# A change to a kernel

A Trainium2 kernel in raw Bass. Each change is traced through the code before it is run; then its result is given, and at the end why.

## The inputs

From the reference program:

~~~python
kernel_name = 'mk_dlrm_tower_d1_rec_r8_8ceab6'
~~~

The reference program's inputs, by name, type and shape:

~~~text
dense_ctx: float32 [512, 16]
ids: int32 [512, 27]
tbl_0: float32 [1250, 128]
tbl_1: float32 [1250, 128]
tbl_2: float32 [1000, 128]
tbl_3: float32 [1000, 128]
tbl_4: float32 [125000, 128]
tbl_5: float32 [12500, 128]
tbl_6: float32 [1000, 128]
tbl_7: float32 [1000, 128]
tbl_8: float32 [1250, 128]
tbl_9: float32 [12500, 128]
tbl_10: float32 [1000, 128]
tbl_11: float32 [1000, 128]
tbl_12: float32 [12500, 128]
tbl_13: float32 [1250, 128]
tbl_14: float32 [12500, 128]
tbl_15: float32 [1000, 128]
tbl_16: float32 [12500, 128]
tbl_17: float32 [12500, 128]
tbl_18: float32 [1000, 128]
tbl_19: float32 [1250, 128]
tbl_20: float32 [1250, 128]
tbl_21: float32 [1000, 128]
tbl_22: float32 [12500, 128]
tbl_23: float32 [1250, 128]
tbl_24: float32 [12500, 128]
tbl_25: float32 [1000, 128]
tbl_26: float32 [1250, 128]
W_top1: float32 [367, 512]
b_top1: float32 [512]
W_top2: float32 [512, 256]
b_top2: float32 [256]
W_top3: float32 [256, 1]
~~~

## The kernel

This version passes the check below.

~~~python
import numpy as np
TABLE_ROWS = [1250, 1250, 1000, 1000, 125000, 12500, 1000, 1000, 1250, 12500, 1000, 1000, 12500, 1250,
              12500, 1000, 12500, 12500, 1000, 1250, 1250, 1000, 12500, 1250, 12500, 1000, 1250]
FEATURES = len(TABLE_ROWS)
BATCH, EMBED, DENSE, HID1, HID2 = 512, 128, 16, 512, 256
PICKED_ROWS = 1000
PICKED = [f for f, rows in enumerate(TABLE_ROWS) if rows == PICKED_ROWS]
FETCHED = [f for f in range(FEATURES) if f not in PICKED]
SLOTS = FETCHED + PICKED
PICKS = len(PICKED)
QUAD = 32
GROUP = 32
GROUPS = BATCH // GROUP
PER_FETCH = 128 // GROUP
FETCHES = len(FETCHED) // PER_FETCH
WIDE = len(FETCHED) - 1
FETCHED_COLS = GROUPS * FETCHES + BATCH // 128
TILE = 128
TILES = BATCH // TILE
GROUPS_PER_TILE = TILE // GROUP
SET = 4
SETS = GROUP // SET
QUAD_COLS = [(1, 8), (8, 15), (15, 21), (21, FEATURES)]
STEPS = max(b - a for a, b in QUAD_COLS)
FREE_QUADS = [c for c, (a, b) in enumerate(QUAD_COLS) if b - a < STEPS]
DENSE_QUAD, DENSE_STEP = 3, STEPS - 1
PE_ORDER = """p0 p1 p2 t0 p3 t1 p4 t2 p5 t3 p6 t4 p7 t5 p8 t6 p9 t7 d0 d1 d2 d3 t8 d4 u0 d5 v0 t9 d6 x0 d7 y0
             t10 d8 u1 t11 d9 v1 t12 d10 x1 d11 y1 t13 d12 u2 t14 d13 v2 t15 d14 x2 d15 y2 z3""".split()
OUT_ORDER = """p0 p1 p2 p3 t0 p4 t1 p5 t2 p6 t3 p7 t4 p8 t5 p9 t6 q9 t7 d0 d1 d2 d3 t8 d4 u0 d5 v0 t9 d6 x0 d7 y0
             t10 d8 u1 t11 d9 v1 t12 d10 x1 d11 y1 t13 d12 u2 t14 d13 v2 t15 d14 x2 d15 y2 z3""".split()
TURNS_AMONG_PICKS = 8
PICK_K = 125
PICK_CHUNKS = PICKED_ROWS // PICK_K
DVE_CHUNKS = PICK_CHUNKS - 1
CHUNKS1, CHUNKS2 = HID1 // 128, HID2 // 128
RAW_RING = 8
TABLE_RING = 3
ONEHOT_RING = 12
def build(nc, table, fetch_ids, pick_ids, pick_tables, dense, w1, b1, w2, b2, w3, y):
    import concourse.bass as bass
    from concourse import mybir
    from contextlib import ExitStack
    F32, F32R, I32 = mybir.dt.float32, mybir.dt.float32r, mybir.dt.int32
    ALU, ACT = mybir.AluOpType, mybir.ActivationFunctionType
    ctx = ExitStack()
    with ctx:
        def sb(name, shape, dt=F32):
            return ctx.enter_context(nc.sbuf_tensor(name, shape, dt))
        def pb(name, shape):
            return ctx.enter_context(nc.psum_tensor(name, shape, F32))
        def sem(name):
            return ctx.enter_context(nc.semaphore(name))
        ids_sb = sb("ids_sb", [128, 2 * FETCHED_COLS + PICK_CHUNKS], I32)
        rows_sb = sb("rows_sb", [128, FETCHED_COLS], I32)
        raw = sb("raw", [128, RAW_RING, FETCHES, EMBED])
        wide_raw = sb("wide_raw", [128, TILES, EMBED])
        pick_ids_sb = sb("pick_ids_sb", [128, PICKS, BATCH], I32)
        pick_rows_sb = sb("pick_rows_sb", [128, PICK_CHUNKS])
        tab = sb("tab", [128, TABLE_RING, PICK_CHUNKS * EMBED])
        tab_hi = sb("tab_hi", [128, TABLE_RING, PICK_CHUNKS * EMBED], F32R)
        tab_lo = sb("tab_lo", [128, TABLE_RING, PICK_CHUNKS * EMBED], F32R)
        onehot = sb("onehot", [128, ONEHOT_RING, BATCH], F32R)
        distance = sb("distance", [128, BATCH])
        emb = sb("emb", [128, BATCH, QUAD])
        dots = sb("dots", [128, STEPS, TILES, SET, TILE // SET])
        w1_sb = sb("w1_sb", [128, STEPS, HID1])
        w2_sb = sb("w2_sb", [128, CHUNKS1, HID2])
        w3_sb = sb("w3_sb", [128, CHUNKS2])
        b1_sb = sb("b1_sb", [128, CHUNKS1])
        b2_sb = sb("b2_sb", [128, CHUNKS2])
        ident = sb("ident", [128, 128])
        zero = sb("zero", [128, 1, 1])
        h1 = sb("h1", [128, CHUNKS1, TILE])
        h2 = sb("h2", [128, CHUNKS2, TILE])
        y_sb = sb("y_sb", [1, BATCH])
        turn_ps = pb("turn_ps", [128, 2, 512])
        dots_ps = pb("dots_ps", [128, 4, 512])
        acc_ps = pb("acc_ps", [128, 2, 512])
        ids_in = sem("ids_in")
        rows_ready = sem("rows_ready")
        zero_ready = sem("zero_ready")
        ident_ready = sem("ident_ready")
        last_raw_in = sem("last_raw_in")
        wide_in = [sem(f"wide_in{n}") for n in range(TILES)]
        raw_in = [sem(f"raw_in{r}") for r in range(RAW_RING)]
        pick_rows_ready = sem("pick_rows_ready")
        pick_ids_in = [sem(f"pick_ids_in{n}") for n in range(PICKS)]
        tab_in = [sem(f"tab_in{r}") for r in range(TABLE_RING)]
        hi_ready = sem("hi_ready")
        lo_ready = sem("lo_ready")
        onehot_ready = sem("onehot_ready")
        distance_ready = sem("distance_ready")
        last_onehot_ready = sem("last_onehot_ready")
        onehot_used = sem("onehot_used")
        pick_out = sem("pick_out")
        turned_a = sem("turned_a")
        turned_b = sem("turned_b")
        turn_out_a = sem("turn_out_a")
        turn_out_b = sem("turn_out_b")
        pad_zero = sem("pad_zero")
        free_zero = sem("free_zero")
        dense_in = sem("dense_in")
        w1_in = sem("w1_in")
        w23_in = sem("w23_in")
        dotted = sem("dotted")
        dots_out_act = sem("dots_out_act")
        dots_out_dve = sem("dots_out_dve")
        layer1_a = sem("layer1_a")
        layer1_b = sem("layer1_b")
        h1_a = sem("h1_a")
        h1_b = sem("h1_b")
        layer2_a = sem("layer2_a")
        layer2_b = sem("layer2_b")
        h2_a = sem("h2_a")
        h2_b = sem("h2_b")
        layer3_done = sem("layer3_done")
        y_ready = sem("y_ready")
        y_written = sem("y_written")
        FIRST_FETCHES = 2
        WIDE_AT = 128 * (FETCHES - FIRST_FETCHES)
        DOTS_OUTS = SET // 2
        kinds = {"p": "pick", "q": "last_pick", "t": "turn", "d": "dots", "u": "layer1_first", "v": "layer1_second",
                 "x": "layer2", "y": "layer3", "z": "last_tile"}
        pe_order, out_order = ([(kinds[x[0]], int(x[1:])) for x in order] for order in (PE_ORDER, OUT_ORDER))
        def last_h1_ps(m):
            return (acc_ps, turn_ps)[m // 2][:, m % 2, 0:TILE]
        def turn_out(engine_copy, g, bank):
            a, b = (0, FIRST_FETCHES) if bank == 0 else (FIRST_FETCHES, FETCHES)
            src = turn_ps[:, bank, 0:(b - a) * 128].rearrange("p (k s f) -> p k s f", s=GROUP, f=PER_FETCH)
            dst = emb[:, g * GROUP:(g + 1) * GROUP, PER_FETCH * a:PER_FETCH * b].rearrange("p s (k f) -> p k s f", f=PER_FETCH)
            return engine_copy(dst, src)
        def wide_out(engine_copy, n):
            return engine_copy(emb[:, n * TILE:(n + 1) * TILE, WIDE], turn_ps[:, 1, WIDE_AT:WIDE_AT + TILE])
        def dots_out(engine_copy, g, samples, out):
            tile, at = g // GROUPS_PER_TILE, SETS * (g % GROUPS_PER_TILE)
            for s in samples:
                for c, (j0, j1) in enumerate(QUAD_COLS):
                    src = dots_ps[QUAD * s:QUAD * (s + 1), g % 4, 0:SETS * FEATURES].rearrange("p (q j) -> p j q", j=FEATURES)[:, j0:j1, :]
                    dst = dots[QUAD * c:QUAD * (c + 1), 0:j1 - j0, tile, s, at:at + SETS]
                    last = engine_copy(dst, src)
                last.then_inc(out, 1)
        def load_table(queue, n):
            rows = pick_tables[n].rearrange("(p c) d -> p (c d)", c=PICK_CHUNKS)
            queue.dma_start(tab[0:120, n % TABLE_RING, :], rows[0:120, :]).then_inc(tab_in[n % TABLE_RING], 16)
            queue.dma_start(tab[120:PICK_K, n % TABLE_RING, :], rows[120:PICK_K, :]).then_inc(tab_in[n % TABLE_RING], 16)
        block = ctx.enter_context(nc.Block())
        @block.sync
        def _(sp):
            sp.dma_start(ids_sb[:, :], fetch_ids).then_inc(ids_in, 16)
            for n in range(PICKS):
                sp.dma_start(pick_ids_sb[:, n, :], pick_ids[n:n + 1, :].broadcast_to([128, BATCH])).then_inc(pick_ids_in[n], 16)
                if n >= TABLE_RING:
                    sp.wait_ge(lo_ready, n - TABLE_RING + 1)
                    sp.wait_ge(hi_ready, n - TABLE_RING + 1)
                load_table(sp, n)
                if n == PICKS - 1:
                    sp.dma_start(w1_sb[:, :, :], w1).then_inc(w1_in, 16)
            sp.dma_start(w2_sb[:, :, :], w2.rearrange("(c p) n -> p c n", p=128)).then_inc(w23_in, 16)
            sp.dma_start(w3_sb[:, :], w3).then_inc(w23_in, 16)
            sp.dma_start(b1_sb[:, :], b1).then_inc(w23_in, 16)
            sp.dma_start(b2_sb[:, :], b2).then_inc(w23_in, 16)
            sp.wait_ge(free_zero, len(FREE_QUADS))
            sp.dma_start(dots[DENSE_QUAD * QUAD:DENSE_QUAD * QUAD + DENSE, DENSE_STEP, :, :, :].rearrange("p n s q -> p (n s q)"), dense).then_inc(dense_in, 16)
            sp.wait_ge(y_ready, TILES)
            sp.dma_start(y, y_sb[:, :]).then_inc(y_written, 16)
            sp.wait_ge(y_written, 16)
        @block.gpsimd
        def _(pool):
            nc.gpsimd.memset(zero[:, :, :], 0.0).then_inc(zero_ready, 1)
            pool.wait_ge(zero_ready, 1)
            nc.gpsimd.memset(ident[:, :], 0.0).then_inc(ident_ready, 1)
            pool.wait_ge(ident_ready, 1)
            nc.gpsimd.affine_select(out=ident[:, :], in_=ident[:, :], compare_op=ALU.not_equal, fill=1.0, base=0,
                                    pattern=[[-1, 128]], channel_multiplier=1).then_inc(ident_ready, 1)
            pool.wait_ge(ident_ready, 2)
            for i, c in enumerate(FREE_QUADS):
                if i >= 1:
                    pool.wait_ge(free_zero, i)
                k0, k1 = QUAD_COLS[c]
                nc.gpsimd.memset(dots[QUAD * c:QUAD * (c + 1), k1 - k0:STEPS, :, :, :], 0.0).then_inc(free_zero, 1)
            pool.wait_ge(rows_ready, 1)
            for g in range(GROUPS):
                if g >= RAW_RING:
                    pool.wait_ge(turned_b, g - RAW_RING + 1)
                if g % GROUPS_PER_TILE == 0:
                    n = g // GROUPS_PER_TILE
                    pool.indirect_dma_start(wide_raw[:, n, :], None, table,
                                            bass.IndirectOffsetOnAxis(rows_sb[:, GROUPS * FETCHES + n:GROUPS * FETCHES + n + 1], 0)).then_inc(
                                                wide_in[n], 16)
                for k in range(FETCHES):
                    at = g * FETCHES + k
                    pool.indirect_dma_start(raw[:, g % RAW_RING, k, :], None, table,
                                            bass.IndirectOffsetOnAxis(rows_sb[:, at:at + 1], 0)).then_inc(
                                                last_raw_in if at == GROUPS * FETCHES - 1 else raw_in[g % RAW_RING], 16)
        @block.vector
        def _(dve):
            def dve_relu(dst, src, bias):
                return nc.vector.tensor_scalar(dst, src, bias, 0.0, ALU.add, ALU.max)
            def low_half(n):
                dve.wait_ge(hi_ready, n + 1)
                dve.wait_ge(tab_in[n % TABLE_RING], 32 * (n // TABLE_RING + 1))
                if n >= TABLE_RING:
                    dve.wait_ge(onehot_used, PICK_CHUNKS * (n - TABLE_RING + 1))
                nc.vector.tensor_tensor(tab_lo[0:PICK_K, n % TABLE_RING, :], tab[0:PICK_K, n % TABLE_RING, :],
                                        tab_hi[0:PICK_K, n % TABLE_RING, :].bitcast(F32), ALU.subtract).then_inc(lo_ready, 1)
            dve.wait_ge(ids_in, 16)
            fetched = FETCHED_COLS
            nc.vector.tensor_tensor(rows_sb[:, :], ids_sb[:, 0:fetched], ids_sb[:, fetched:2 * fetched], ALU.add).then_inc(rows_ready, 1)
            nc.vector.tensor_copy(pick_rows_sb[:, :], ids_sb[:, 2 * fetched:2 * fetched + PICK_CHUNKS]).then_inc(pick_rows_ready, 1)
            dve.wait_ge(pick_rows_ready, 1)
            for kind, n in out_order:
                if kind == "pick":
                    dve.wait_ge(pick_ids_in[n], 16)
                    for c in range(DVE_CHUNKS):
                        if n >= 1 and c == 1:
                            low_half(n)
                        at = n * PICK_CHUNKS + c
                        if at >= ONEHOT_RING:
                            dve.wait_ge(onehot_used, at - ONEHOT_RING + 1)
                        nc.vector.tensor_scalar(onehot[0:PICK_K, at % ONEHOT_RING, :], pick_ids_sb[0:PICK_K, n, :],
                                                pick_rows_sb[0:PICK_K, c:c + 1], None, ALU.is_equal).then_inc(onehot_ready, 1)
                    if n == 0:
                        low_half(n)
                elif kind == "turn" and n >= TURNS_AMONG_PICKS:
                    dve.wait_ge(turned_b, n + 1)
                    if n % GROUPS_PER_TILE == 0:
                        wide_out(nc.vector.tensor_copy, n // GROUPS_PER_TILE)
                    turn_out(nc.vector.tensor_copy, n, 1).then_inc(turn_out_b, 1)
                elif kind == "dots":
                    dve.wait_ge(dotted, n + 1)
                    dots_out(nc.vector.tensor_copy, n, (2, 3), dots_out_dve)
                elif kind == "layer1_second":
                    if n == 0:
                        dve.wait_ge(w23_in, 64)
                    if n >= 1:
                        dve.wait_ge(layer2_b, n)
                    dve.wait_ge(layer1_b, n + 1)
                    for m in (2, 3):
                        last = dve_relu(h1[:, m, :], acc_ps[:, 1, 128 * (m - 2):128 * (m - 1)], b1_sb[:, m:m + 1])
                    last.then_inc(h1_b, 1)
                elif kind == "layer2":
                    if n >= 1:
                        dve.wait_ge(layer3_done, n)
                    dve.wait_ge(layer2_b, n + 1)
                    dve_relu(h2[:, 1, :], acc_ps[:, 1, 0:TILE], b2_sb[:, 1:2]).then_inc(h2_b, 1)
                elif kind == "last_tile":
                    dve.wait_ge(layer2_b, n)
                    for i, m in enumerate((1, 3)):
                        dve.wait_ge(layer1_b, n + 1 + i)
                        dve_relu(h1[:, m, :], last_h1_ps(m), b1_sb[:, m:m + 1]).then_inc(h1_b, 1)
                    dve.wait_ge(layer3_done, n)
                    dve.wait_ge(layer2_b, n + 1)
                    dve_relu(h2[:, 1, :], dots_ps[:, 1, 0:TILE], b2_sb[:, 1:2]).then_inc(h2_b, 1)
        @block.scalar
        def _(act):
            def act_relu(dst, src, bias):
                return nc.scalar.activation(dst, src, ACT.Relu, bias=bias)
            def y_out_of_psum(n):
                act.wait_ge(layer3_done, n + 1)
                nc.scalar.copy(y_sb[:, n * TILE:(n + 1) * TILE].rearrange("p (q s) -> p s q", s=SET),
                               acc_ps[0:1, 0, 0:TILE].rearrange("p (s q) -> p s q", s=SET)).then_inc(y_ready, 1)
            def high_half(n):
                act.wait_ge(tab_in[n % TABLE_RING], 32 * (n // TABLE_RING + 1))
                if n >= TABLE_RING:
                    act.wait_ge(onehot_used, PICK_CHUNKS * (n - TABLE_RING + 1))
                nc.scalar.copy(tab_hi[0:PICK_K, n % TABLE_RING, :], tab[0:PICK_K, n % TABLE_RING, :]).then_inc(hi_ready, 1)
            def id_distance(n):
                act.wait_ge(pick_ids_in[n], 16)
                if n >= 1:
                    act.wait_ge(last_onehot_ready, n)
                nc.scalar.activation(distance[0:PICK_K, :], pick_ids_sb[0:PICK_K, n, :], ACT.Abs, scale=-1.0,
                                     bias=pick_rows_sb[0:PICK_K, DVE_CHUNKS:PICK_CHUNKS]).then_inc(distance_ready, 1)
            def last_onehot(n):
                at = n * PICK_CHUNKS + DVE_CHUNKS
                if at >= ONEHOT_RING:
                    act.wait_ge(onehot_used, at - ONEHOT_RING + 1)
                act.wait_ge(distance_ready, n + 1)
                nc.scalar.activation(onehot[0:PICK_K, at % ONEHOT_RING, :], distance[0:PICK_K, :], ACT.Relu, scale=-1.0,
                                     bias=1.0).then_inc(last_onehot_ready, 1)
            def pick_out_of_psum(n):
                act.wait_ge(onehot_used, PICK_CHUNKS * (n + 1))
                nc.scalar.copy(emb[:, :, len(FETCHED) + n], acc_ps[:, n % 2, :]).then_inc(pick_out, 1)
            act.wait_ge(zero_ready, 1)
            nc.scalar.copy(emb[:, :, FEATURES:QUAD], zero.broadcast_to([128, BATCH, QUAD - FEATURES])).then_inc(pad_zero, 1)
            for kind, n in out_order:
                if kind == "pick":
                    if n == 0:
                        act.wait_ge(pick_rows_ready, 1)
                        id_distance(0)
                    if n >= 1 and n + 1 < PICKS:
                        high_half(n + 1)
                    last_onehot(n)
                    if n == 0:
                        high_half(0)
                        high_half(1)
                    else:
                        pick_out_of_psum(n - 1)
                    if n + 1 < PICKS:
                        id_distance(n + 1)
                elif kind == "last_pick":
                    pick_out_of_psum(n)
                elif kind == "turn":
                    act.wait_ge(turned_a, n + 1)
                    turn_out(nc.scalar.copy, n, 0).then_inc(turn_out_a, 1)
                    if n < TURNS_AMONG_PICKS:
                        act.wait_ge(turned_b, n + 1)
                        if n % GROUPS_PER_TILE == 0:
                            wide_out(nc.scalar.copy, n // GROUPS_PER_TILE)
                        turn_out(nc.scalar.copy, n, 1).then_inc(turn_out_b, 1)
                elif kind == "dots":
                    act.wait_ge(dotted, n + 1)
                    dots_out(nc.scalar.copy, n, (0, 1), dots_out_act)
                elif kind == "layer1_first":
                    if n == 0:
                        act.wait_ge(w23_in, 64)
                    if n >= 1:
                        act.wait_ge(layer2_b, n)
                    act.wait_ge(layer1_a, n + 1)
                    for m in (0, 1):
                        last = act_relu(h1[:, m, :], acc_ps[:, 0, 128 * m:128 * (m + 1)], b1_sb[:, m:m + 1])
                    last.then_inc(h1_a, 1)
                elif kind == "layer2":
                    if n >= 1:
                        act.wait_ge(layer3_done, n)
                    act.wait_ge(layer2_a, n + 1)
                    act_relu(h2[:, 0, :], acc_ps[:, 0, 0:TILE], b2_sb[:, 0:1]).then_inc(h2_a, 1)
                elif kind == "layer3":
                    y_out_of_psum(n)
                elif kind == "last_tile":
                    act.wait_ge(layer2_b, n)
                    for i, m in enumerate((0, 2)):
                        act.wait_ge(layer1_a, n + 1 + i)
                        act_relu(h1[:, m, :], last_h1_ps(m), b1_sb[:, m:m + 1]).then_inc(h1_a, 1)
                    act.wait_ge(layer3_done, n)
                    act.wait_ge(layer2_a, n + 1)
                    act_relu(h2[:, 0, :], dots_ps[:, 0, 0:TILE], b2_sb[:, 0:1]).then_inc(h2_a, 1)
                    y_out_of_psum(n)
        @block.tensor
        def _(pe):
            def layer1(n, m, out):
                for t in range(STEPS):
                    last = nc.tensor.matmul(out, w1_sb[:, t, 128 * m:128 * (m + 1)], dots[:, t, n, :, :].rearrange("p s q -> p (s q)"),
                                            start=t == 0, stop=t == STEPS - 1)
                return last
            def layer2(k, m, out):
                return nc.tensor.matmul(out, w2_sb[:, k, 128 * m:128 * (m + 1)], h1[:, k, :], start=k == 0, stop=k == CHUNKS1 - 1)
            def layer3(n):
                for k in range(CHUNKS2):
                    pe.wait_ge((h2_a, h2_b)[k], n + 1)
                    last = nc.tensor.matmul(acc_ps[0:1, 0, 0:TILE], w3_sb[:, k:k + 1], h2[:, k, :], start=k == 0, stop=k == CHUNKS2 - 1)
                last.then_inc(layer3_done, 1)
            def tile_dots_out(n):
                pe.wait_ge(dots_out_act, DOTS_OUTS * GROUPS_PER_TILE * (n + 1))
                pe.wait_ge(dots_out_dve, DOTS_OUTS * GROUPS_PER_TILE * (n + 1))
                if n >= 1:
                    pe.wait_ge(y_ready, n)
                    pe.wait_ge(h2_b, n)
            def keep_warm(products):
                for _ in range(products):
                    nc.tensor.matmul(turn_ps[:, 1, 0:128], ident[:, :], ident[:, :], start=True, stop=True)
            pe.wait_ge(ident_ready, 2)
            keep_warm(11)
            for kind, n in pe_order:
                if kind == "pick":
                    pe.wait_ge(hi_ready, n + 1)
                    if n >= 1:
                        pe.wait_ge(lo_ready, n + 1)
                    if n >= 2:
                        pe.wait_ge(pick_out, n - 1)
                    passes = [[(tab_hi, c)] for c in range(PICK_CHUNKS)] + [[(tab_lo, c)] for c in range(PICK_CHUNKS)]
                    if n >= 1:
                        passes = [[(tab_hi, c), (tab_lo, c)] for c in range(PICK_CHUNKS)]
                    for products in passes:
                        for part, c in products:
                            if part is tab_hi:
                                if c < DVE_CHUNKS:
                                    pe.wait_ge(onehot_ready, n * DVE_CHUNKS + c + 1)
                                else:
                                    pe.wait_ge(last_onehot_ready, n + 1)
                            elif n == 0 and c == 0:
                                pe.wait_ge(lo_ready, 1)
                            last = nc.tensor.matmul(acc_ps[:, n % 2, :], part[0:PICK_K, n % TABLE_RING, EMBED * c:EMBED * (c + 1)],
                                                    onehot[0:PICK_K, (n * PICK_CHUNKS + c) % ONEHOT_RING, :],
                                                    start=part is tab_hi and c == 0,
                                                    stop=part is tab_lo and c == PICK_CHUNKS - 1)
                        if part is tab_lo:
                            last.then_inc(onehot_used, 1)
                elif kind == "turn":
                    fetches = FETCHES * (n // RAW_RING + 1) - (n == GROUPS - 1)
                    pe.wait_ge(raw_in[n % RAW_RING], 16 * fetches)
                    if n >= 1:
                        pe.wait_ge(turn_out_a, n)
                    for k in range(FETCHES):
                        if k == FIRST_FETCHES and n >= 1:
                            pe.wait_ge(turn_out_b, n)
                        if (n, k) == (GROUPS - 1, FETCHES - 1):
                            pe.wait_ge(last_raw_in, 16)
                        bank, at = (0, k) if k < FIRST_FETCHES else (1, k - FIRST_FETCHES)
                        last = nc.tensor.transpose(turn_ps[:, bank, 128 * at:128 * (at + 1)], raw[:, n % RAW_RING, k, :], ident[:, :])
                        if k == FIRST_FETCHES - 1:
                            last.then_inc(turned_a, 1)
                    if n % GROUPS_PER_TILE == 0:
                        pe.wait_ge(wide_in[n // GROUPS_PER_TILE], 16)
                        last = nc.tensor.transpose(turn_ps[:, 1, WIDE_AT:WIDE_AT + TILE], wide_raw[:, n // GROUPS_PER_TILE, :], ident[:, :])
                    last.then_inc(turned_b, 1)
                elif kind == "dots":
                    if n == 0:
                        pe.wait_ge(pad_zero, 1)
                        pe.wait_ge(pick_out, PICKS)
                    pe.wait_ge(turn_out_a, n + 1)
                    pe.wait_ge(turn_out_b, n + 1)
                    if n >= 4:
                        pe.wait_ge(dots_out_act, DOTS_OUTS * (n - 3))
                        pe.wait_ge(dots_out_dve, DOTS_OUTS * (n - 3))
                    for q in range(SETS):
                        for s in range(SET):
                            sample = emb[:, n * GROUP + SET * q + s, :]
                            last = nc.tensor.matmul(dots_ps[QUAD * s:QUAD * (s + 1), n % 4, FEATURES * q:FEATURES * (q + 1)],
                                                    sample, sample[:, 0:FEATURES], start=True, stop=True)
                    last.then_inc(dotted, 1)
                elif kind == "layer1_first":
                    tile_dots_out(n)
                    if n == 0:
                        pe.wait_ge(w1_in, 16)
                        pe.wait_ge(dense_in, 16)
                    for m in (0, 1):
                        last = layer1(n, m, acc_ps[:, 0, 128 * m:128 * (m + 1)])
                    last.then_inc(layer1_a, 1)
                elif kind == "layer1_second":
                    for m in (2, 3):
                        last = layer1(n, m, acc_ps[:, 1, 128 * (m - 2):128 * (m - 1)])
                    last.then_inc(layer1_b, 1)
                elif kind == "layer2":
                    pe.wait_ge(h1_a, n + 1)
                    if n == 0:
                        pe.wait_ge(w23_in, 64)
                    for m in range(CHUNKS2):
                        for k in range(CHUNKS1):
                            if m == 0 and k == 2:
                                pe.wait_ge(h1_b, n + 1)
                            last = layer2(k, m, acc_ps[:, m, 0:TILE])
                        last.then_inc((layer2_a, layer2_b)[m], 1)
                elif kind == "layer3":
                    layer3(n)
                else:
                    tile_dots_out(n)
                    for m in range(CHUNKS1):
                        layer1(n, m, last_h1_ps(m)).then_inc((layer1_a, layer1_b)[m % 2], 1)
                    for k in range(CHUNKS1):
                        pe.wait_ge((h1_a, h1_b)[k % 2], n + 1 + k // 2)
                        for m in range(CHUNKS2):
                            last = layer2(k, m, dots_ps[:, m, 0:TILE])
                            if k == CHUNKS1 - 1:
                                last.then_inc((layer2_a, layer2_b)[m], 1)
                    layer3(n)
def kernel(**inputs):
    import concourse.bacc as bacc
    from concourse import mybir
    from concourse.bass_utils import run_bass_kernel_spmd
    tables = [np.ascontiguousarray(inputs[f"tbl_{f}"]) for f in range(FEATURES)]
    ids = np.ascontiguousarray(inputs["ids"])
    def fetch_layout(a):
        near = a[:, :WIDE].reshape(GROUPS, GROUP, FETCHES, PER_FETCH).transpose(1, 3, 0, 2).reshape(128, -1)
        return np.concatenate([near, a[:, WIDE].reshape(TILES, TILE).T], axis=1)
    fetch_ids = fetch_layout(ids[:, FETCHED])
    starts = np.concatenate([[0], np.cumsum([TABLE_ROWS[f] for f in FETCHED])[:-1]]).astype(np.int32)
    base = fetch_layout(np.broadcast_to(starts, (BATCH, len(FETCHED))))
    pick_rows = np.arange(128 * PICK_CHUNKS, dtype=np.int32).reshape(128, PICK_CHUNKS)
    W1 = np.ascontiguousarray(inputs["W_top1"])
    w1 = np.zeros((4, QUAD, STEPS, HID1), W1.dtype)
    for c, (j0, j1) in enumerate(QUAD_COLS):
        for j in range(j0, j1):
            for i in range(j):
                lo, hi = sorted((SLOTS[i], SLOTS[j]))
                w1[c, i, j - j0] = W1[hi * (hi - 1) // 2 + lo]
    w1[DENSE_QUAD, 0:DENSE, DENSE_STEP] = W1[FEATURES * (FEATURES - 1) // 2:]
    arrays = {
        "table": np.concatenate([tables[f] for f in FETCHED]),
        "fetch_ids": np.concatenate([fetch_ids, base, pick_rows], axis=1),
        "pick_ids": ids[:, PICKED].T,
        **{f"pick_table{n}": tables[f] for n, f in enumerate(PICKED)},
        "dense": inputs["dense_ctx"].reshape(TILES, TILE // SET, SET, DENSE).transpose(3, 0, 2, 1).reshape(DENSE, BATCH),
        "w1": w1.reshape(128, STEPS, HID1),
        "b1": inputs["b_top1"].reshape(CHUNKS1, 128).T,
        "w2": inputs["W_top2"],
        "b2": inputs["b_top2"].reshape(CHUNKS2, 128).T,
        "w3": inputs["W_top3"].reshape(CHUNKS2, 128).T,
    }
    arrays = {k: np.ascontiguousarray(a) for k, a in arrays.items()}
    nc = bacc.Bacc("TRN2", target_bir_lowering=False, num_devices=1)
    ap = {k: nc.dram_tensor(f"in_{k}", a.shape, mybir.dt.from_np(a.dtype), kind="ExternalInput").ap() for k, a in arrays.items()}
    y = nc.dram_tensor("out_y", (1, BATCH), mybir.dt.float32, kind="ExternalOutput").ap()
    build(nc, ap["table"], ap["fetch_ids"], ap["pick_ids"], [ap[f"pick_table{n}"] for n in range(PICKS)],
          ap["dense"], ap["w1"], ap["b1"], ap["w2"], ap["b2"], ap["w3"], y)
    r = run_bass_kernel_spmd(nc, [{f"in_{k}": a for k, a in arrays.items()}], core_ids=[0])
    return r.results[0]["out_y"].reshape(BATCH, 1)
~~~

## The check

Each version is built for the chip and then run in the instruction-level simulator with its race detector on. The run must end, and the outputs must be finite and agree with the reference within bounds. A version can fail by a data race, a semaphore race, a deadlock, NaN or inf, wrong values, a read of memory that it has not written, or a refusal by the build. The simulator fills memory that was never written with NaN and refuses most reads of bytes that still belong to an earlier tile. The race detector takes semaphore waits and drains, with what follows from them, as order. Queue order serves between TensorE's matmuls and transposes, except in the row-tile case below; on another engine it does not order a compute instruction's write after an earlier compute instruction's read, whatever the distance. It also counts as data races, when nothing orders them, two engines on one PSUM bank and 32-partition quadrant, reads included; two matmuls from different row tiles of one tiling mode into one bank and quadrant; and two Pool instructions in which different Q7 cores both read or both write the same 16 partitions, the cores being counted from each operand's start partition. A wait on an engine's compute instruction covers its earlier compute instructions. Most reads of SBUF or PSUM bytes last written under another tensor's name are refused, padding included.

## Change 1, to the kernel above

~~~diff
--- before.py
+++ after.py
@@ -24,23 +24,27 @@
 STEPS = max(b - a for a, b in QUAD_COLS)
 FREE_QUADS = [c for c, (a, b) in enumerate(QUAD_COLS) if b - a < STEPS]
 DENSE_QUAD, DENSE_STEP = 3, STEPS - 1
-PE_ORDER = """p0 p1 p2 t0 p3 t1 p4 t2 p5 t3 p6 t4 p7 t5 p8 t6 p9 t7 d0 d1 d2 d3 t8 d4 u0 d5 v0 t9 d6 x0 d7 y0
+PE_ORDER = """p0 t0 p1 t1 t2 p2 t3 p3 t4 t5 p4 t6 t7 d0 d1 d2 d3 t8 d4 u0 d5 v0 t9 d6 x0 d7 y0
              t10 d8 u1 t11 d9 v1 t12 d10 x1 d11 y1 t13 d12 u2 t14 d13 v2 t15 d14 x2 d15 y2 z3""".split()
-OUT_ORDER = """p0 p1 p2 p3 t0 p4 t1 p5 t2 p6 t3 p7 t4 p8 t5 p9 t6 q9 t7 d0 d1 d2 d3 t8 d4 u0 d5 v0 t9 d6 x0 d7 y0
+OUT_ORDER = """p0 p1 t0 p2 t1 t2 p3 t3 p4 t4 t5 q4 t6 t7 d0 d1 d2 d3 t8 d4 u0 d5 v0 t9 d6 x0 d7 y0
              t10 d8 u1 t11 d9 v1 t12 d10 x1 d11 y1 t13 d12 u2 t14 d13 v2 t15 d14 x2 d15 y2 z3""".split()
 TURNS_AMONG_PICKS = 8
+PAIRS = PICKS // 2
 PICK_K = 125
 PICK_CHUNKS = PICKED_ROWS // PICK_K
+TABLE_COLS = PICK_CHUNKS * EMBED
 DVE_CHUNKS = PICK_CHUNKS - 1
+LOW_PARTS = PICK_CHUNKS // 2
 CHUNKS1, CHUNKS2 = HID1 // 128, HID2 // 128
 RAW_RING = 8
-TABLE_RING = 3
-ONEHOT_RING = 12
+TABLE_RING = 2
+ONEHOT_RING = 8
+W1_NEAR = 2 * TABLE_COLS // HID1
 def build(nc, table, fetch_ids, pick_ids, pick_tables, dense, w1, b1, w2, b2, w3, y):
     import concourse.bass as bass
     from concourse import mybir
     from contextlib import ExitStack
-    F32, F32R, I32 = mybir.dt.float32, mybir.dt.float32r, mybir.dt.int32
+    F32, F32R, I32, I16 = mybir.dt.float32, mybir.dt.float32r, mybir.dt.int32, mybir.dt.int16
     ALU, ACT = mybir.AluOpType, mybir.ActivationFunctionType
     ctx = ExitStack()
     with ctx:
@@ -54,16 +58,15 @@
         rows_sb = sb("rows_sb", [128, FETCHED_COLS], I32)
         raw = sb("raw", [128, RAW_RING, FETCHES, EMBED])
         wide_raw = sb("wide_raw", [128, TILES, EMBED])
-        pick_ids_sb = sb("pick_ids_sb", [128, PICKS, BATCH], I32)
+        pick_ids_sb = sb("pick_ids_sb", [128, PICKS * BATCH], I16)
         pick_rows_sb = sb("pick_rows_sb", [128, PICK_CHUNKS])
-        tab = sb("tab", [128, TABLE_RING, PICK_CHUNKS * EMBED])
-        tab_hi = sb("tab_hi", [128, TABLE_RING, PICK_CHUNKS * EMBED], F32R)
-        tab_lo = sb("tab_lo", [128, TABLE_RING, PICK_CHUNKS * EMBED], F32R)
-        onehot = sb("onehot", [128, ONEHOT_RING, BATCH], F32R)
-        distance = sb("distance", [128, BATCH])
+        tab = sb("tab", [128, TABLE_RING, 2, TABLE_COLS])
+        tab_hi = sb("tab_hi", [128, TABLE_RING, 2, TABLE_COLS], F32R)
+        tab_lo = sb("tab_lo", [128, TABLE_RING, 2, TABLE_COLS], F32R)
+        onehot = sb("onehot", [128, ONEHOT_RING, 2 * BATCH], F32R)
+        distance = sb("distance", [128, 2 * BATCH])
         emb = sb("emb", [128, BATCH, QUAD])
         dots = sb("dots", [128, STEPS, TILES, SET, TILE // SET])
-        w1_sb = sb("w1_sb", [128, STEPS, HID1])
         w2_sb = sb("w2_sb", [128, CHUNKS1, HID2])
         w3_sb = sb("w3_sb", [128, CHUNKS2])
         b1_sb = sb("b1_sb", [128, CHUNKS1])
@@ -84,8 +87,8 @@
         wide_in = [sem(f"wide_in{n}") for n in range(TILES)]
         raw_in = [sem(f"raw_in{r}") for r in range(RAW_RING)]
         pick_rows_ready = sem("pick_rows_ready")
-        pick_ids_in = [sem(f"pick_ids_in{n}") for n in range(PICKS)]
-        tab_in = [sem(f"tab_in{r}") for r in range(TABLE_RING)]
+        pick_ids_in = [sem(f"pick_ids_in{n}") for n in range(2)]
+        tab_in = [sem(f"tab_in{n}") for n in range(PICKS)]
         hi_ready = sem("hi_ready")
         lo_ready = sem("lo_ready")
         onehot_ready = sem("onehot_ready")
@@ -139,26 +142,52 @@
                     dst = dots[QUAD * c:QUAD * (c + 1), 0:j1 - j0, tile, s, at:at + SETS]
                     last = engine_copy(dst, src)
                 last.then_inc(out, 1)
-        def load_table(queue, n):
-            rows = pick_tables[n].rearrange("(p c) d -> p (c d)", c=PICK_CHUNKS)
-            queue.dma_start(tab[0:120, n % TABLE_RING, :], rows[0:120, :]).then_inc(tab_in[n % TABLE_RING], 16)
-            queue.dma_start(tab[120:PICK_K, n % TABLE_RING, :], rows[120:PICK_K, :]).then_inc(tab_in[n % TABLE_RING], 16)
+        def w1_at(t):
+            near = (PAIRS % TABLE_RING, t) if t < W1_NEAR else ((PAIRS - 1) % TABLE_RING, t - W1_NEAR)
+            return tab[:, near[0], :, :].rearrange("p i x -> p (i x)")[:, HID1 * near[1]:HID1 * (near[1] + 1)]
+        def load_w1(queue, t0, t1):
+            slot = (PAIRS if t0 == 0 else PAIRS - 1) % TABLE_RING
+            queue.dma_start(tab[:, slot, :, :].rearrange("p i x -> p (i x)")[:, 0:HID1 * (t1 - t0)],
+                            w1[:, t0:t1, :].rearrange("p t n -> p (t n)")).then_inc(w1_in, 16)
+        def load_tables(queue, n0, n1):
+            dst = tab[:, n0 // 2 % TABLE_RING, n0 % 2:n0 % 2 + n1 - n0, :]
+            for p0, p1 in ((0, 112), (112, PICK_K)):
+                queue.dma_start(dst[p0:p1], pick_tables[p0:p1, n0:n1, :]).then_inc(tab_in[n0], 16)
+        def load_pick_ids(queue, part):
+            n0, n1 = ((0, 2), (2, PICKS))[part]
+            queue.dma_start(pick_ids_sb[:, n0 * BATCH:n1 * BATCH],
+                            pick_ids[0:1, n0 * BATCH:n1 * BATCH].broadcast_to([128, (n1 - n0) * BATCH])).then_inc(pick_ids_in[part], 16)
+        def table_in(n):
+            return tab_in[n if n < 2 else n // 2 * 2]
+        def pair_ids(p):
+            return pick_ids_sb[0:PICK_K, 2 * p * BATCH:2 * (p + 1) * BATCH]
+        def pair_out(engine_copy, p, s0, s1):
+            at = len(FETCHED) + 2 * p
+            src = dots_ps[:, 2 * (p % 2):2 * (p % 2) + 2, s0:s1].rearrange("p b s -> p s b")
+            return engine_copy(emb[:, s0:s1, at:at + 2], src)
         block = ctx.enter_context(nc.Block())
         @block.sync
         def _(sp):
             sp.dma_start(ids_sb[:, :], fetch_ids).then_inc(ids_in, 16)
-            for n in range(PICKS):
-                sp.dma_start(pick_ids_sb[:, n, :], pick_ids[n:n + 1, :].broadcast_to([128, BATCH])).then_inc(pick_ids_in[n], 16)
-                if n >= TABLE_RING:
-                    sp.wait_ge(lo_ready, n - TABLE_RING + 1)
-                    sp.wait_ge(hi_ready, n - TABLE_RING + 1)
-                load_table(sp, n)
-                if n == PICKS - 1:
-                    sp.dma_start(w1_sb[:, :, :], w1).then_inc(w1_in, 16)
+            load_pick_ids(sp, 0)
+            load_tables(sp, 0, 1)
+            load_tables(sp, 1, 2)
+            load_pick_ids(sp, 1)
+            load_tables(sp, 2, 4)
+            for p in range(TABLE_RING, PAIRS):
+                sp.wait_ge(hi_ready, 2 * (p - TABLE_RING + 1))
+                sp.wait_ge(lo_ready, LOW_PARTS * (p - TABLE_RING + 1))
+                load_tables(sp, 2 * p, 2 * p + 2)
+            sp.wait_ge(hi_ready, 2 * (PAIRS - 1))
+            sp.wait_ge(lo_ready, LOW_PARTS * (PAIRS - 1))
+            load_w1(sp, 0, W1_NEAR)
             sp.dma_start(w2_sb[:, :, :], w2.rearrange("(c p) n -> p c n", p=128)).then_inc(w23_in, 16)
             sp.dma_start(w3_sb[:, :], w3).then_inc(w23_in, 16)
             sp.dma_start(b1_sb[:, :], b1).then_inc(w23_in, 16)
             sp.dma_start(b2_sb[:, :], b2).then_inc(w23_in, 16)
+            sp.wait_ge(hi_ready, 2 * PAIRS)
+            sp.wait_ge(lo_ready, LOW_PARTS * PAIRS)
+            load_w1(sp, W1_NEAR, STEPS)
             sp.wait_ge(free_zero, len(FREE_QUADS))
             sp.dma_start(dots[DENSE_QUAD * QUAD:DENSE_QUAD * QUAD + DENSE, DENSE_STEP, :, :, :].rearrange("p n s q -> p (n s q)"), dense).then_inc(dense_in, 16)
             sp.wait_ge(y_ready, TILES)
@@ -196,13 +225,16 @@
         def _(dve):
             def dve_relu(dst, src, bias):
                 return nc.vector.tensor_scalar(dst, src, bias, 0.0, ALU.add, ALU.max)
-            def low_half(n):
-                dve.wait_ge(hi_ready, n + 1)
-                dve.wait_ge(tab_in[n % TABLE_RING], 32 * (n // TABLE_RING + 1))
-                if n >= TABLE_RING:
-                    dve.wait_ge(onehot_used, PICK_CHUNKS * (n - TABLE_RING + 1))
-                nc.vector.tensor_tensor(tab_lo[0:PICK_K, n % TABLE_RING, :], tab[0:PICK_K, n % TABLE_RING, :],
-                                        tab_hi[0:PICK_K, n % TABLE_RING, :].bitcast(F32), ALU.subtract).then_inc(lo_ready, 1)
+            def low_half(p, part):
+                if part == 0:
+                    dve.wait_ge(hi_ready, 2 * p + 2)
+                    for n in (2 * p, 2 * p + 1):
+                        dve.wait_ge(table_in(n), 32)
+                    if p >= TABLE_RING:
+                        dve.wait_ge(onehot_used, PICK_CHUNKS * (p - TABLE_RING + 1))
+                cols = slice(2 * EMBED * part, 2 * EMBED * (part + 1))
+                nc.vector.tensor_tensor(tab_lo[0:PICK_K, p % TABLE_RING, :, cols], tab[0:PICK_K, p % TABLE_RING, :, cols],
+                                        tab_hi[0:PICK_K, p % TABLE_RING, :, cols].bitcast(F32), ALU.subtract).then_inc(lo_ready, 1)
             dve.wait_ge(ids_in, 16)
             fetched = FETCHED_COLS
             nc.vector.tensor_tensor(rows_sb[:, :], ids_sb[:, 0:fetched], ids_sb[:, fetched:2 * fetched], ALU.add).then_inc(rows_ready, 1)
@@ -210,17 +242,18 @@
             dve.wait_ge(pick_rows_ready, 1)
             for kind, n in out_order:
                 if kind == "pick":
-                    dve.wait_ge(pick_ids_in[n], 16)
+                    dve.wait_ge(pick_ids_in[n >= 1], 16)
                     for c in range(DVE_CHUNKS):
-                        if n >= 1 and c == 1:
-                            low_half(n)
                         at = n * PICK_CHUNKS + c
                         if at >= ONEHOT_RING:
                             dve.wait_ge(onehot_used, at - ONEHOT_RING + 1)
-                        nc.vector.tensor_scalar(onehot[0:PICK_K, at % ONEHOT_RING, :], pick_ids_sb[0:PICK_K, n, :],
+                        nc.vector.tensor_scalar(onehot[0:PICK_K, at % ONEHOT_RING, :], pair_ids(n),
                                                 pick_rows_sb[0:PICK_K, c:c + 1], None, ALU.is_equal).then_inc(onehot_ready, 1)
-                    if n == 0:
-                        low_half(n)
+                        if n >= 1 and c % 2 == 0:
+                            low_half(n, c // 2)
+                    if n == 0:
+                        for part in range(LOW_PARTS):
+                            low_half(n, part)
                 elif kind == "turn" and n >= TURNS_AMONG_PICKS:
                     dve.wait_ge(turned_b, n + 1)
                     if n % GROUPS_PER_TILE == 0:
@@ -260,42 +293,50 @@
                 nc.scalar.copy(y_sb[:, n * TILE:(n + 1) * TILE].rearrange("p (q s) -> p s q", s=SET),
                                acc_ps[0:1, 0, 0:TILE].rearrange("p (s q) -> p s q", s=SET)).then_inc(y_ready, 1)
             def high_half(n):
-                act.wait_ge(tab_in[n % TABLE_RING], 32 * (n // TABLE_RING + 1))
-                if n >= TABLE_RING:
-                    act.wait_ge(onehot_used, PICK_CHUNKS * (n - TABLE_RING + 1))
-                nc.scalar.copy(tab_hi[0:PICK_K, n % TABLE_RING, :], tab[0:PICK_K, n % TABLE_RING, :]).then_inc(hi_ready, 1)
-            def id_distance(n):
-                act.wait_ge(pick_ids_in[n], 16)
-                if n >= 1:
-                    act.wait_ge(last_onehot_ready, n)
-                nc.scalar.activation(distance[0:PICK_K, :], pick_ids_sb[0:PICK_K, n, :], ACT.Abs, scale=-1.0,
+                p = n // 2
+                act.wait_ge(table_in(n), 32)
+                if p >= TABLE_RING:
+                    act.wait_ge(onehot_used, PICK_CHUNKS * (p - TABLE_RING + 1))
+                nc.scalar.copy(tab_hi[0:PICK_K, p % TABLE_RING, n % 2, :], tab[0:PICK_K, p % TABLE_RING, n % 2, :]).then_inc(hi_ready, 1)
+            def id_distance(p):
+                act.wait_ge(pick_ids_in[p >= 1], 16)
+                if p >= 1:
+                    act.wait_ge(last_onehot_ready, p)
+                nc.scalar.activation(distance[0:PICK_K, :], pair_ids(p), ACT.Abs, scale=-1.0,
                                      bias=pick_rows_sb[0:PICK_K, DVE_CHUNKS:PICK_CHUNKS]).then_inc(distance_ready, 1)
-            def last_onehot(n):
-                at = n * PICK_CHUNKS + DVE_CHUNKS
+            def last_onehot(p):
+                at = p * PICK_CHUNKS + DVE_CHUNKS
                 if at >= ONEHOT_RING:
                     act.wait_ge(onehot_used, at - ONEHOT_RING + 1)
-                act.wait_ge(distance_ready, n + 1)
+                act.wait_ge(distance_ready, p + 1)
                 nc.scalar.activation(onehot[0:PICK_K, at % ONEHOT_RING, :], distance[0:PICK_K, :], ACT.Relu, scale=-1.0,
                                      bias=1.0).then_inc(last_onehot_ready, 1)
-            def pick_out_of_psum(n):
-                act.wait_ge(onehot_used, PICK_CHUNKS * (n + 1))
-                nc.scalar.copy(emb[:, :, len(FETCHED) + n], acc_ps[:, n % 2, :]).then_inc(pick_out, 1)
+            def pick_out_of_psum(p):
+                act.wait_ge(onehot_used, PICK_CHUNKS * (p + 1))
+                if p < PAIRS - 1:
+                    pair_out(nc.scalar.copy, p, 0, BATCH).then_inc(pick_out, 1)
+                else:
+                    pair_out(nc.scalar.copy, p, 0, BATCH // 2).then_inc(pick_out, 1)
+                    pair_out(nc.scalar.copy, p, BATCH // 2, BATCH).then_inc(pick_out, 1)
             act.wait_ge(zero_ready, 1)
             nc.scalar.copy(emb[:, :, FEATURES:QUAD], zero.broadcast_to([128, BATCH, QUAD - FEATURES])).then_inc(pad_zero, 1)
             for kind, n in out_order:
                 if kind == "pick":
                     if n == 0:
                         act.wait_ge(pick_rows_ready, 1)
+                        high_half(0)
                         id_distance(0)
-                    if n >= 1 and n + 1 < PICKS:
-                        high_half(n + 1)
+                        high_half(1)
+                    if n >= 1 and n + 1 < PAIRS:
+                        high_half(2 * n + 2)
+                        high_half(2 * n + 3)
                     last_onehot(n)
                     if n == 0:
-                        high_half(0)
-                        high_half(1)
+                        high_half(2)
+                        high_half(3)
                     else:
                         pick_out_of_psum(n - 1)
-                    if n + 1 < PICKS:
+                    if n + 1 < PAIRS:
                         id_distance(n + 1)
                 elif kind == "last_pick":
                     pick_out_of_psum(n)
@@ -339,7 +380,7 @@
         def _(pe):
             def layer1(n, m, out):
                 for t in range(STEPS):
-                    last = nc.tensor.matmul(out, w1_sb[:, t, 128 * m:128 * (m + 1)], dots[:, t, n, :, :].rearrange("p s q -> p (s q)"),
+                    last = nc.tensor.matmul(out, w1_at(t)[:, 128 * m:128 * (m + 1)], dots[:, t, n, :, :].rearrange("p s q -> p (s q)"),
                                             start=t == 0, stop=t == STEPS - 1)
                 return last
             def layer2(k, m, out):
@@ -362,28 +403,28 @@
             keep_warm(11)
             for kind, n in pe_order:
                 if kind == "pick":
-                    pe.wait_ge(hi_ready, n + 1)
-                    if n >= 1:
-                        pe.wait_ge(lo_ready, n + 1)
                     if n >= 2:
                         pe.wait_ge(pick_out, n - 1)
-                    passes = [[(tab_hi, c)] for c in range(PICK_CHUNKS)] + [[(tab_lo, c)] for c in range(PICK_CHUNKS)]
-                    if n >= 1:
-                        passes = [[(tab_hi, c), (tab_lo, c)] for c in range(PICK_CHUNKS)]
-                    for products in passes:
-                        for part, c in products:
-                            if part is tab_hi:
-                                if c < DVE_CHUNKS:
-                                    pe.wait_ge(onehot_ready, n * DVE_CHUNKS + c + 1)
-                                else:
-                                    pe.wait_ge(last_onehot_ready, n + 1)
-                            elif n == 0 and c == 0:
-                                pe.wait_ge(lo_ready, 1)
-                            last = nc.tensor.matmul(acc_ps[:, n % 2, :], part[0:PICK_K, n % TABLE_RING, EMBED * c:EMBED * (c + 1)],
-                                                    onehot[0:PICK_K, (n * PICK_CHUNKS + c) % ONEHOT_RING, :],
-                                                    start=part is tab_hi and c == 0,
-                                                    stop=part is tab_lo and c == PICK_CHUNKS - 1)
-                        if part is tab_lo:
+                    chunks = range(PICK_CHUNKS)
+                    order = [(c, i, part) for c in chunks for i in (0, 1) for part in (tab_hi, tab_lo)]
+                    if n == 0:
+                        order = [(c, i, tab_hi) for i in (0, 1) for c in chunks] + [(c, i, tab_lo) for c in chunks for i in (0, 1)]
+                    for c, i, part in order:
+                        if part is tab_hi and i == 0:
+                            if c == 0:
+                                pe.wait_ge(hi_ready, 1 if n == 0 else 2 * n + 2)
+                            if c < DVE_CHUNKS:
+                                pe.wait_ge(onehot_ready, n * DVE_CHUNKS + c + 1)
+                            else:
+                                pe.wait_ge(last_onehot_ready, n + 1)
+                        elif part is tab_hi and n == 0 and c == 0:
+                            pe.wait_ge(hi_ready, 2)
+                        elif part is tab_lo and i == 0 and c % 2 == 0:
+                            pe.wait_ge(lo_ready, LOW_PARTS * n + c // 2 + 1)
+                        last = nc.tensor.matmul(dots_ps[:, 2 * (n % 2) + i, :], part[0:PICK_K, n % TABLE_RING, i, EMBED * c:EMBED * (c + 1)],
+                                                onehot[0:PICK_K, (n * PICK_CHUNKS + c) % ONEHOT_RING, BATCH * i:BATCH * (i + 1)],
+                                                start=part is tab_hi and c == 0, stop=part is tab_lo and c == PICK_CHUNKS - 1)
+                        if part is tab_lo and i == 1:
                             last.then_inc(onehot_used, 1)
                 elif kind == "turn":
                     fetches = FETCHES * (n // RAW_RING + 1) - (n == GROUPS - 1)
@@ -406,7 +447,9 @@
                 elif kind == "dots":
                     if n == 0:
                         pe.wait_ge(pad_zero, 1)
-                        pe.wait_ge(pick_out, PICKS)
+                        pe.wait_ge(pick_out, PAIRS)
+                    if n == GROUPS // 2:
+                        pe.wait_ge(pick_out, PAIRS + 1)
                     pe.wait_ge(turn_out_a, n + 1)
                     pe.wait_ge(turn_out_b, n + 1)
                     if n >= 4:
@@ -421,7 +464,7 @@
                 elif kind == "layer1_first":
                     tile_dots_out(n)
                     if n == 0:
-                        pe.wait_ge(w1_in, 16)
+                        pe.wait_ge(w1_in, 32)
                         pe.wait_ge(dense_in, 16)
                     for m in (0, 1):
                         last = layer1(n, m, acc_ps[:, 0, 128 * m:128 * (m + 1)])
@@ -477,8 +520,8 @@
     arrays = {
         "table": np.concatenate([tables[f] for f in FETCHED]),
         "fetch_ids": np.concatenate([fetch_ids, base, pick_rows], axis=1),
-        "pick_ids": ids[:, PICKED].T,
-        **{f"pick_table{n}": tables[f] for n, f in enumerate(PICKED)},
+        "pick_ids": np.ascontiguousarray(ids[:, PICKED].T).view(np.int16)[:, ::2].reshape(1, -1),
+        "pick_tables": np.stack([tables[f].reshape(PICK_K, TABLE_COLS) for f in PICKED], axis=1),
         "dense": inputs["dense_ctx"].reshape(TILES, TILE // SET, SET, DENSE).transpose(3, 0, 2, 1).reshape(DENSE, BATCH),
         "w1": w1.reshape(128, STEPS, HID1),
         "b1": inputs["b_top1"].reshape(CHUNKS1, 128).T,
@@ -490,7 +533,7 @@
     nc = bacc.Bacc("TRN2", target_bir_lowering=False, num_devices=1)
     ap = {k: nc.dram_tensor(f"in_{k}", a.shape, mybir.dt.from_np(a.dtype), kind="ExternalInput").ap() for k, a in arrays.items()}
     y = nc.dram_tensor("out_y", (1, BATCH), mybir.dt.float32, kind="ExternalOutput").ap()
-    build(nc, ap["table"], ap["fetch_ids"], ap["pick_ids"], [ap[f"pick_table{n}"] for n in range(PICKS)],
+    build(nc, ap["table"], ap["fetch_ids"], ap["pick_ids"], ap["pick_tables"],
           ap["dense"], ap["w1"], ap["b1"], ap["w2"], ap["b2"], ap["w3"], y)
     r = run_bass_kernel_spmd(nc, [{f"in_{k}": a for k, a in arrays.items()}], core_ids=[0])
     return r.results[0]["out_y"].reshape(BATCH, 1)
~~~

### Trace

1. Hunks, in order.
- `PE_ORDER` and `OUT_ORDER`: ten single picks become five pairs among turns t0..t7. New constants: `PAIRS`=5, `TABLE_COLS`=1024, `LOW_PARTS`=4, `TABLE_RING`=2, `ONEHOT_RING`=8, `W1_NEAR`=4.
- Buffers: `pick_ids_sb` becomes int16; `tab`, `tab_hi`, `tab_lo`, `onehot` and `distance` are reshaped; `w1_sb` is removed.
- Semaphores: `pick_ids_in` has 2, `tab_in` has one per table.
- New helpers: `w1_at`, `load_w1`, `load_tables`, `load_pick_ids`, `table_in`, `pair_ids`, `pair_out`.
- SP: new load sequence, with w1 loaded into `tab`.
- DVE: `low_half(p, part)` in four parts.
- ACT: `high_half` still per table; `id_distance`, `last_onehot` and `pick_out_of_psum` per pair.
- PE: layer 1 weights from `tab`; pick products into `dots_ps` banks 2*(n%2)+i; d0 waits `pick_out` 5, d8 waits 6, u0 waits `w1_in` 32.
- Host: `pick_ids` as int16, `pick_tables` stacked.

2. Constants. The value 1000 occurs ten times in `TABLE_ROWS`, so `PICKS`=10, 17 features are fetched, `FETCHES`=4, `STEPS`=7. `W1_NEAR` = 2*1024/512 = 4.

3. SBUF bytes per partition. New: ids 576, rows 272, raw 16384, wide_raw 2048, pick ids 10240, pick rows 32, three table buffers 49152, onehot 32768, distance 4096, emb 65536, dots 14336, w2 4096, w3/b1/b2 32, ident 512, zero 4, h1 2048, h2 1024, y 2048: 205204. Before: the changed buffers held 98304 with `w1_sb`, against 96256 now, so the total was 207252. It shrinks, and is under the 208 KiB (212992) that the Trainium skill's SBUF page gives as usable. PSUM is unchanged at 8 banks.

4. Host layout. `.view(np.int16)[:, ::2]` takes the low half of each int32; the ids index 1000 rows, so the value is whole. `reshape(1,-1)` puts pick n at n*512, as `pair_ids(p)` reads. `tables[f].reshape(125, 1024)` puts row 8p+c at partition p, columns 128c; `pick_rows` holds 8p+c. They match. An int16 stream is a legal input for both VectorE and ScalarE in SBUF; its value converts exactly.

5. Table loads. `load_tables(sp,0,1)` puts 2 x 16 on `tab_in[0]`, the next on `tab_in[1]`, pairs 1..4 on `tab_in[2,4,6,8]`. `table_in(n)` gives exactly these, and each wait is for 32, the full count of both DMAs. Partitions 0..111 and 112..124 are all that is read. Pair 2 overwrites slot 0 after `hi_ready`>=2 and `lo_ready`>=4, which end every read of pair 0; pair 4 after 6 and 12. Ordered.

6. Is w1 put over live tables? Part one, t=0..3, goes to slot 5%2=1, last used by pair 3, after `hi_ready` 8 and `lo_ready` 16 (pairs 0..3 complete). Part two, t=4..6, goes to slot 0 after 10 and 20. `w1_at(3)` reads slot 1 columns 1536..2047; `w1_at(4)` slot 0 columns 0..511. Both agree with `load_w1`, all 128 partitions are written under the name `tab`, and `pe.wait_ge(w1_in, 32)` closes the read.

7. Onehot ring. Slot = c, so slots 0..6 are always DVE's and slot 7 ACT's. Pair 1, c=0: at=8, wait `onehot_used` 1, which PE gives after chunk 0's i=1 low product, the last of four reads of that slot (in pair 0 all high products are earlier). ACT at=15 waits 8. Last: at=39 waits 32. `distance` is rewritten after `last_onehot_ready` p. Closed.

8. High and low halves. `high_half(4)` overwrites `tab_hi` slot 0 after `onehot_used` 8. Is DVE's read of `tab_hi` for pair 0 also finished? PE's low products waited on `lo_ready` up to 4, so it follows. `low_half(2,0)` waits `hi_ready` 6, `tab_in[4]` 32, `onehot_used` 8; parts 1..3 come after those waits on the same queue. Parts are issued after c=0,2,4,6, which is four. Part k covers columns 256k..256k+255, chunks 2k and 2k+1 of both tables; PE waits `LOW_PARTS * n + c // 2 + 1` at even c. Pair 0: i=1 high waits `hi_ready` 2. Pair 1 waits 4; ACT's order 0,1,2,3 gives that.

9. Accumulation groups. Each bank gets one `start` at the high c=0 product and a `stop` at low c=7. The groups interleave across two banks, never within one; PSUM's page says a `first_mm` clears bits in its own bank only. `dots_ps[:, b, :]` with 512 fp32 is one bank. Pair n>=2 waits `pick_out` n-1, i.e. the copy of pair n-2 out of the same two banks. n=4 waits 3. Pairs 0..3 increment once each, so the count holds.

10. `pair_out` reads two banks on ScalarE, 1024 elements with a [128,512,2] view. The Trainium skill's advanced details say one instruction may read several PSUM banks. The destination `emb` columns 17+2p and 18+2p end at 26; padding starts at 27.

11. The sharpest place: d0 writes `dots_ps` bank 0 after `pick_out` 5, which only covers the first half of pair 4. The second half, samples 256..511, still reads banks 0 and 1. Could PE collide with it? PE's order is `p4 t6 t7 d0`. Turn 7 executes `pe.wait_ge(turn_out_a, 7)`, which needs ACT's t6 copy. ACT's order is `q4 t6`, so both half copies precede it, and the check counts a wait on an engine's compute instruction as covering its earlier compute instructions. The collision is ordered away. d8, whose samples start at 256, waits 6 besides.

12. Deadlock walk.
- PE p0 needs ACT's high 0,1 and `last_onehot(0)` and DVE's chunks and lows: all free of later waits.
- ACT p1: `high_half(4)` needs 8 and SP's pair 2, both from pair 0. PE t0, then p1, proceeds.
- PE t1 needs ACT t0, behind ACT p1, whose waits are at most 8.
- PE t2 needs ACT t1, behind ACT p2: `high_half(6)` and `pick_out_of_psum(1)` need 16, given by PE p1, earlier on PE. SP's pair 3 needs `lo_ready` 8, from DVE p1.
- PE p2 needs `hi_ready` 6 (ACT p1) and `pick_out` 1.
- ACT p3 needs 24, from PE p2; PE t3 needs ACT t2, ahead of p3. PE p3 needs `hi_ready` 8 and `last_onehot_ready` 4: available.
- PE t5 needs ACT t4, behind ACT p4, which needs 32, from PE p3. PE p4 needs `hi_ready` 10 from ACT p3, whose table load needs `lo_ready` 12 from DVE p2.
- ACT q4 needs 40 from PE p4; PE t6 needs ACT t5, ahead of q4; PE t7 needs ACT t6, behind q4, satisfied.
- SP's second w1 load needs 10 and 20: DVE p4 gives it. No cycle.

13. Remaining: `acc_ps` is no longer touched before u0, so layer 1 is its first writer. DVE has no `last_pick` branch and correctly skips q4. Raw ring waits are unchanged. The d1..d3 banks hold only pairs already copied out. Each changed semaphore is raised by one engine in order, or by DMAs waited at full count.

14. Weighing. No step leaves a fault. The riskiest new access is d0's write into bank 0 beside ACT's second half copy, closed by t7's `pe.wait_ge(turn_out_a, n)`; next is w1 over `tab`, closed by the `hi_ready`/`lo_ready` waits. What remains is builder acceptance of small forms such as `dst[p0:p1]`. The forecast is a pass.

Verdict before the run: it passes the check (chance of passing: 89 in 100).

### Result

The version passed the check.

## Why change 1 passed

A near version failed with a data race:

~~~text
PsumBankConflict: PSUM bank conflict (core 0): Activation READ(dots_ps) and the earlier DVE READ(dots_ps) both use PSUM bank 2, partitions 0-31, and nothing orders them: the earlier instruction is DVE instruction #58 and engine Activation is only synchronized with DVE instructions through #57.
Prior Instruction I-427 : DVE TensorCopy wait:S[onehot_used]>=40 out=[dt.float32@emb_set+8217:[[16384, 128], [32, 256], [1, 2]]] in=[dt.float32@dots_ps_set+256:[[2048, 128], [1, 256], [512, 2]]]  update:S[last_pick_out]++1
[cut]
~~~

From that version to this one:

~~~diff
--- before.py
+++ after.py
@@ -97,5 +97,4 @@
         onehot_used = sem("onehot_used")
         pick_out = sem("pick_out")
-        last_pick_out = sem("last_pick_out")
         turned_a = sem("turned_a")
         turned_b = sem("turned_b")
@@ -256,7 +255,4 @@
                         for part in range(LOW_PARTS):
                             low_half(n, part)
-                elif kind == "last_pick":
-                    dve.wait_ge(onehot_used, PICK_CHUNKS * PAIRS)
-                    pair_out(nc.vector.tensor_copy, n, BATCH // 2, BATCH).then_inc(last_pick_out, 1)
                 elif kind == "turn" and n >= TURNS_AMONG_PICKS:
                     dve.wait_ge(turned_b, n + 1)
@@ -318,5 +314,9 @@
             def pick_out_of_psum(p):
                 act.wait_ge(onehot_used, PICK_CHUNKS * (p + 1))
-                pair_out(nc.scalar.copy, p, 0, BATCH if p < PAIRS - 1 else BATCH // 2).then_inc(pick_out, 1)
+                if p < PAIRS - 1:
+                    pair_out(nc.scalar.copy, p, 0, BATCH).then_inc(pick_out, 1)
+                else:
+                    pair_out(nc.scalar.copy, p, 0, BATCH // 2).then_inc(pick_out, 1)
+                    pair_out(nc.scalar.copy, p, BATCH // 2, BATCH).then_inc(pick_out, 1)
             act.wait_ge(zero_ready, 1)
             nc.scalar.copy(emb[:, :, FEATURES:QUAD], zero.broadcast_to([128, BATCH, QUAD - FEATURES])).then_inc(pad_zero, 1)
@@ -449,5 +449,6 @@
                         pe.wait_ge(pad_zero, 1)
                         pe.wait_ge(pick_out, PAIRS)
-                        pe.wait_ge(last_pick_out, 1)
+                    if n == GROUPS // 2:
+                        pe.wait_ge(pick_out, PAIRS + 1)
                     pe.wait_ge(turn_out_a, n + 1)
                     pe.wait_ge(turn_out_b, n + 1)
~~~

The riskiest place is the last pair's copy. Its source is `dots_ps[:, 0:2, ...]`, since 4 % 2 = 0, split at sample 256. Both halves touch the same two banks in every partition. Here both run on ScalarE, as `pair_out(nc.scalar.copy, p, 0, BATCH // 2)` and then `pair_out(nc.scalar.copy, p, BATCH // 2, BATCH)`, so no two engines read one bank.

The near version gave the second half to VectorE. The named prior instruction matches: it waits `onehot_used` >= 40, reads `dots_ps` from element 256, and updates `last_pick_out`. ScalarE waited only on the same `onehot_used`, so nothing ordered the two reads. The Activation partner is not printed; likely it is the first half. The message's bank 2 is likely the physical number of `dots_ps` bank 0, behind `turn_ps`.

The deciding rule comes from the check, the message and the PSUM page: two engines may not use one bank and quadrant at once, reads included and disjoint columns included.

PE's overwrite of those banks, bank 0 by d0 and bank 1 by d1, is held back by turn 7's `pe.wait_ge(turn_out_a, n)`, because ScalarE issues q4 before t6. The second half's `emb` samples are first needed at d8, which has `pe.wait_ge(pick_out, PAIRS + 1)`.

On a chip. No chip run of this version is shown, and a pass in the simulator leaves that open.

The trace in hindsight. The forecast was right. Step 11 decided it: `pe.wait_ge(turn_out_a, 7)` needs ScalarE's t6 copy, which follows both halves of q4, and d8 starts at sample 8 * 32 = 256. The byte total 205204, the semaphore targets and the deadlock walk recount as written.

Step 11 tested only PE against the second half; that both halves sit on one engine, the point on which the near version failed, was taken without comment. Step 14 left builder acceptance of `dst[p0:p1]` open as a guess; the pass settles it for this build. The pass also leaves no doubt, for the simulator, about the int16 ids and the two-bank read.

To carry over. When a copy out of PSUM is split in two, check whether the halves share a bank and quadrant: on two engines even disjoint-column reads need a wait between them. Then find the wait that orders the next matmul into that bank after the later half.
